# A change to a kernel

A Trainium2 kernel in raw Bass. Each change is traced through the code before it is run; then its result is given, and at the end why.

## The inputs

From the reference program:

~~~python
kernel_name = 'mk_cond_seq_d4_seqx_r8_6aba9f'
~~~

The reference program's inputs, by name, type and shape:

~~~text
x: float32 [2, 512, 128]
itok_B_0_15: int32 [2]
condB_theta: float32 [2]
condB_phi: float32 [2]
itok_B_34_63: int32 [2]
fside_Bx16xSxS_0: float32 [2, 16, 512, 512]
itok_B_6_14: int32 [2]
mask_Bx1xSxS_bk0: bool [2, 1, 512, 512]
L0_cond_down_W: float32 [32, 128]
L0_cond_down_b: float32 [32]
L0_cond_up_W: float32 [128, 32]
L0_cond_up_b: float32 [128]
L0_cond_expert_W: float32 [16, 32, 32]
L0_cond_expert_b: float32 [16, 32]
L0_cond_domain_emb: float32 [16, 32]
L0_cond_ln_gamma: float32 [128]
L0_cond_ln_beta: float32 [128]
L2_cond_W_ada: float32 [128, 256]
L2_cond_b_ada: float32 [256]
L2_cond_Wq: float32 [128, 128]
L2_cond_bq: float32 [128]
L2_cond_Wk: float32 [128, 128]
L2_cond_bk: float32 [128]
L2_cond_Wv: float32 [128, 128]
L2_cond_bv: float32 [128]
L2_cond_Wo: float32 [128, 128]
L2_cond_bo: float32 [128]
L2_cond_W1: float32 [128, 512]
L2_cond_b1: float32 [512]
L2_cond_W2: float32 [512, 128]
L2_cond_b2: float32 [128]
L2_cond_g2: float32 [128]
L2_cond_beta2: float32 [128]
L3_cond_ln_g: float32 [128]
L3_cond_ln_b: float32 [128]
L3_cond_subj_emb: float32 [32, 64]
L3_cond_hyp_w1: float32 [64, 128]
L3_cond_hyp_b1: float32 [128]
L3_cond_hyp_w2: float32 [128, 128]
L3_cond_hyp_b2: float32 [128]
L3_cond_sty_w1: float32 [128, 64]
L3_cond_sty_b1: float32 [64]
L3_cond_sty_w2: float32 [64, 256]
L3_cond_sty_b2: float32 [256]
L3_cond_router_w: float32 [128, 8]
L3_cond_exp_w1: float32 [8, 128, 512]
L3_cond_exp_b1: float32 [8, 512]
L3_cond_exp_w2: float32 [8, 512, 128]
L3_cond_exp_b2: float32 [8, 128]
~~~

## The kernel

This version passes the check below. Parts that the changes do not touch are left out, as marked.

~~~python
import math
from contextlib import ExitStack
import numpy as np
import concourse.bass as bass
from concourse import mybir
from concourse.alu_op_type import AluOpType as ALU
F32 = mybir.dt.float32
BF16 = mybir.dt.bfloat16
F32R = mybir.dt.float32r
I32 = mybir.dt.int32
U8 = mybir.dt.uint8
ACT = mybir.ActivationFunctionType
AX_X = mybir.AxisListType.X
P = 128
B, S, D = 2, 512, 128
TOK = B * S
NT = TOK // P
QT = S // P
A = 32
E0 = 16
NH, DH = 16, 8
HG = 4
NG = B * NH // HG
FF = 512
FT = FF // P
NE = 8
SUBJ, SE = 32, 64
VW = DH + 1
PARTS = 3
PRODUCTS = 8
UNITS = NG * QT
RING = 6
LAG = 5
LN_EPS = 1e-5
MASKED = -1e30
ROUND = 1.5 * 2.0 ** 23
TWO_PI = (6.28125, 0.00193500518798828125, 2 * math.pi - 6.28125 - 0.00193500518798828125)
PI_BELOW = 3.1415925
EARLY = (("ident", P), ("freq", 1), ("iota16", E0), ("row", 1), ("down", A))
LATE = (("w_ada", 2 * D), ("b_ada", 2), ("wq", D), ("wk", D), ("wv", D), ("wo", D), ("bq", 1), ("bk", 1),
        ("g2", 1), ("beta2", 1), ("ln_g", 1), ("ln_b", 1), ("router", NE), ("hyp_w2", D), ("hyp_b1", 1),
        ("hyp_b2", 1), ("sty_w1", D // 2), ("sty_b2", 2), ("b1", FT), ("exp_b1", NE * FT), ("w1", FF), ("w2", FF))
PACK32 = (("expert_w", E0 * A), ("expert_b", E0), ("emb", E0), ("down_b", 1), ("subj", SE), ("eye", A))
PACK64 = (("hyp_w1", D), ("sty_b1", 1), ("sty_w2", 2 * D))
ROWS = (("gamma", D), ("beta", D), ("bv", D), ("bo", D), ("b2", D))
(TURN_CTX0, TURN_CTX1, TURN_BACK, PROJECT, TURN_H, FF1_0, FF1_1, FF1_2, FF1_3, FF2, TURN_H3, ROUTE, TURN_GATES,
 GATED_BIAS) = STEPS = range(14)
FINISH_AT = (43, 45, 47, 49, 53, 56, 58, 60, 62, 64, 67, 69)
POOL_RESTS = (2, 3)
FINISH = {at: step for step, at in enumerate(FINISH_AT)}
def width(columns):
    return sum(n for _, n in columns)
def columns_of(tile, columns):
    out, at = {}, 0
    for name, n in columns:
        out[name] = tile[:, at:at + n]
        at += n
    return out
def build(nc, x_t, early_d, late_d, pack32_d, up_d, pack64_d, rows_d, ids_d, ang_d, bias_d, mask_d,
          w1_d, w2_d, eb2_d, out_d):
    with ExitStack() as ctx:
        def sb(name, shape, dt=F32):
            return ctx.enter_context(nc.sbuf_tensor(name, shape, dt))
        def sem(name):
            return ctx.enter_context(nc.semaphore(name))
        def sems(name, n=B):
            return [sem(f"{name}{i}") for i in range(n)]
        bank = [ctx.enter_context(nc.psum_tensor(f"bank{i}", [P, 512], F32)) for i in range(8)]
        score_ps, turned_ps, ctx_ps, aux_ps = bank[0:4], bank[4:6], bank[6], bank[7]
        q_dram = nc.dram_tensor("q_parts", (B, PRODUCTS, D, S), BF16).ap()
        k_dram = nc.dram_tensor("k_parts", (B, PRODUCTS, D, S), BF16).ap()
# ... lines 72 to 84 left out
        k_st = sb("k_st", [P, NH // HG, 2, S], BF16)
        v_all = sb("v_all", [P, NG, QT, HG, VW])
        v_st = sb("v_st", [P, 2, QT, HG, 32])
        mask = sb("mask", [P, NT, S], U8)
        mask_bf = sb("mask_bf", [P, QT, S], BF16)
        diag_masked = sb("diag_masked", [P, P], BF16)
        ctx_t = sb("ctx_t", [P, NH // HG, S])
        row_max = sb("row_max", [P, RING * HG])
        all_masked = sb("all_masked", [P, 3, NT])
        xt = sb("xt", [P, TOK])
        xn = sb("xn", [P, NT, D])
# ... lines 96 to 119 left out
        with ExitStack() as scope:
            def shared(name, shape, dt=F32):
                return scope.enter_context(nc.sbuf_tensor(name, shape, dt))
# ... lines 123 to 147 left out
        def rounded(ap):
            return ap.bitcast(F32R)
# ... lines 150 to 190 left out
        def wait(eng, semaphore, value):
            if value > 0:
                eng.wait_ge(semaphore, value)
        def chained(eng, semaphore):
            count = [0]
            def link(instruction):
                count[0] += 1
                instruction.then_inc(semaphore, 1)
                eng.wait_ge(semaphore, count[0])
            return link
        def half(b):
            return slice(QT * b, QT * b + QT)
        def tokens(b):
            return slice(S * b, S * b + S)
        def seeded_by_vector(unit, j):
            if j == 2:
                return unit % 2 == 1 if unit < UNITS // B else 2 * unit >= FINISH_AT[TURN_H]
            return j == 0
        def seeded_by_tensor(unit, j):
            return j == 3 and unit >= UNITS // B
# ... lines 211 to 220 left out
        def _(sp):
# ... lines 222 to 230 left out
            def load_bias(unit):
                group, tile, slot = unit // QT, unit % QT, unit % RING
                sp.dma_start(ring[:, slot, :, :],
                             bias_d[group, :, tile * P:(tile + 1) * P, :].rearrange("h p k -> p h k")
                             ).then_inc(bias_in[slot], 16)
            def write_parts(b):
                for level, arrived in enumerate((part_hi, part_mid, part_lo)):
                    for kind, dram in enumerate((q_dram, k_dram)):
                        sp.wait_ge(arrived, 2 * b + kind + 1)
                        rows_of = (range(PARTS * level, min(PARTS * level + PARTS, PRODUCTS)) if kind == 0
                                   else range(level, PRODUCTS, PARTS))
                        dest = dram[b, rows_of.start:rows_of.stop:rows_of.step]
                        source = parts[b][:, kind, level:level + 1, :].to_broadcast([P, len(rows_of), S])
                        sp.dma_start(dest.rearrange("r d s -> d r s"), source).then_inc(stacks_out[b], 16)
            def load_stack(group):
                b, g = group // (NH // HG), group % (NH // HG)
                for stack, dram in ((q_st, q_dram), (k_st, k_dram)):
                    source = dram[b].rearrange("r (g h c t) s -> g h r c (t s)", g=NH // HG, h=2, c=DH)
                    for h in range(2):
                        sp.dma_start(stack[64 * h:64 * h + 64, g, :, :].rearrange("p t s -> p (t s)"),
                                     source[g, h]).then_inc(stack_in[g], 16)
# ... lines 252 to 262 left out
            for u in range(RING, UNITS):
# ... lines 264 to 266 left out
                if (u + RING) % QT == 0 and NH // HG <= group < NG:
                    sp.wait_ge(qk_done, HG * QT * (group - NH // HG + 1))
                    load_stack(group)
            sp.wait_ge(pv_done, QT * (NG - 1))
            for e in range(NE):
                sp.dma_start(w_e[:, e, 0, :], w1_d[e]).then_inc(experts_in[e], 16)
# ... lines 273 to 279 left out
        def _(pool):
# ... lines 281 to 287 left out
            link(pool.tensor_scalar(trig_k, trig_x, 1 / (2 * math.pi), ROUND, ALU.mult, ALU.add))
            link(pool.tensor_scalar(trig_k, trig_k, ROUND, 0.0, ALU.subtract, ALU.add))
            for part in TWO_PI:
                link(pool.tensor_scalar(trig[:, 0:6], trig_k, -part, 0.0, ALU.mult, ALU.add))
                link(pool.tensor_tensor(trig_x, trig_x, trig[:, 0:6], ALU.add))
            link(pool.tensor_scalar(trig_x, trig_x, PI_BELOW, -PI_BELOW, ALU.min, ALU.max))
            link(pool.tensor_scalar(trig_k, trig_x, 0.0, 2.0, ALU.max, ALU.mult))
            link(pool.tensor_tensor(trig_k, trig_x, trig_k, ALU.subtract))
            link(pool.tensor_scalar(trig_k, trig_k, math.pi / 2, 0.0, ALU.add, ALU.add))
            link(pool.tensor_copy(trig[0:SE, 0:2], trig_x[0:SE, 0:2]))
# ... lines 298 to 303 left out
            def quads(ap):
                return ap.rearrange("p (i q e) -> p i q e", q=2, e=2)
# ... lines 306 to 320 left out
            def inverse_root(b, n):
                pool.wait_ge(var_ready[b], n + 1)
                pool.tensor_tensor(rstd[:, half(b)], rstd[:, half(b)], minus_half[:, :], ALU.pow
                                   ).then_inc(rstd_ready[b], 1)
            def swap(b):
                pool.wait_ge(norm_ready[b], 1)
                z = zn[:, half(b), :].rearrange("p t (i e) -> p t i e", e=2)
                o = swapped[:, half(b), :].rearrange("p t (i e) -> p t i e", e=2)
                w = rot_b[:, b:b + 1, :].to_broadcast([P, QT, D]).rearrange("p t (i e) -> p t i e", e=2)
                for e in range(2):
                    last = pool.tensor_tensor(o[:, :, :, e], z[:, :, :, 1 - e], w[:, :, :, e], ALU.mult)
                last.then_inc(swap_done, 1)
# ... lines 333 to 338 left out
            pool.wait_ge(in_mask, 16)
            pool.tensor_scalar(diag_masked[:, :], ident, MASKED, 0.0, ALU.mult, ALU.add)
            pool.tensor_copy(mask_bf[:, :, :], mask[:, half(1), :]).then_inc(mask_bf_ready, 1)
            def shift(unit, j):
                slot, n = unit % RING, (unit % RING) * HG + j
                pool.wait_ge(sum_done, HG * unit + j + 1)
                pool.tensor_scalar(ring[:, slot, j, :], ring[:, slot, j, :], -1.0, row_max[:, n:n + 1],
                                   ALU.mult, ALU.add).then_inc(shift_done, 1)
            def finish(b, step):
                if step in (PROJECT, FF2):
                    inverse_root(b, 2 if step == PROJECT else 3)
                if step == TURN_H3:
                    pool.wait_ge(t_var[b], 1)
                    pool.tensor_tensor(t_coef[:, 0, b:b + 1], t_coef[:, 0, b:b + 1], minus_half[:, 0:1], ALU.pow
                                       ).then_inc(t_rstd[b], 1)
            for s in range(UNITS + LAG):
                for j in range(HG):
                    if s < UNITS:
                        shift(s, j)
                    if j % 2 and 2 * s + j // 2 - 1 in FINISH:
                        finish(0, FINISH[2 * s + j // 2 - 1])
            def rests(e):
                for layer in range(2):
                    pool.wait_ge(w_hi_ready, 2 * e + layer + 1)
                    pool.tensor_tensor(rounded(w_rest[:, e, layer, :]), w_e[:, e, layer, :], w_hi[:, e, layer, :],
                                       ALU.subtract).then_inc(w_ready, 1)
            rests(0)
            rests(1)
            for c in range(B * NE):
                for f in POOL_RESTS:
                    pool.wait_ge(hid_hi_ready, c * FT + f + 1)
                    pool.tensor_tensor(rounded(hid_rest[:, c % 2, f, :]), hid[:, c % 2, f, :],
                                       hid_hi[:, c % 2, f, :], ALU.subtract).then_inc(pool_hid_ready, 1)
                if c + 2 < NE:
                    rests(c + 2)
                for step in STEPS[2 * c:2 * c + 2]:
                    finish(1, step)
        @block.scalar
        def _(act):
            act.dma_start(ids_i[:, :], ids_d.partition_broadcast(P)).then_inc(in_ids, 16)
            act.dma_start(angles[:, :], ang_d.partition_broadcast(P)).then_inc(in_angles, 16)
            act.dma_start(pack32[:, :], pack32_d).then_inc(in_p32, 16)
            act.wait_ge(in_p32, 16)
            for b in range(B):
                act.wait_ge(down_done, b + 1)
                act.activation(ad_h[:, tokens(b)], bank[b][0:A, :], ACT.Gelu, bias=W32["down_b"]
                               ).then_inc(gelu_ready, 1)
            act.wait_ge(trig_ready, 1)
            act.activation(trig, trig, ACT.Sin).then_inc(sin_done, 1)
            act.wait_ge(sin_done, 1)
            act.activation(silu_e, trig[:, 0:2], ACT.Exp, scale=-1.0).then_inc(silu_exp_done, 1)
            def root(b, n):
                act.wait_ge(var_ready[b], n + 1)
                act.activation(rstd[:, half(b)], rstd[:, half(b)], ACT.Sqrt).then_inc(rstd_ready[b], 1)
# ... lines 393 to 406 left out
            def affine(b):
                act.wait_ge(turned[b], 1)
                act.wait_ge(ada_ready, 1)
                act.activation(xt[:, tokens(b)], bank[(0, 4)[b]][:, :], ACT.Identity, bias=ada[:, 2 + b:3 + b],
                               scale=ada[:, b:b + 1]).then_inc(affine_done[b], 1)
            def split(b, level, arrived, done):
                for kind in range(2):
                    act.wait_ge(arrived, 2 * b + kind + 1)
                    act.activation(parts[b][:, kind, level, :], qk_f[b][:, 2 * kind + level, :], ACT.Copy
                                   ).then_inc(done, 1)
# ... lines 417 to 429 left out
            def seed(unit, j):
                if unit == 0:
                    act.wait_ge(primed, 1)
                    act.wait_ge(in_mask, 16)
                else:
                    act.wait_ge(sum_done, HG * (unit - 1) + j + 1)
                act.activation(score_ps[j][:, :], mask[:, unit // (NG // B * QT) * QT + unit % QT, :], ACT.Copy,
                               scale=MASKED).then_inc(seeded[j], 1)
            def exp(unit, j):
                group, qt = unit // QT, unit % QT
                if qt == 0 and j == 0:
                    wait(act, pv_done, QT * (group - 1))
                if unit == QT and j == 0:
                    act.wait_ge(stacks_out[1], 16 * 2 * PARTS)
                act.wait_ge(tr_done, HG * unit + j + 1)
                act.activation(probs[:, group % 2, j, :, qt * P:(qt + 1) * P],
                               turned_ps[j % 2][:, :].rearrange("p (k q) -> p k q", k=QT),
                               ACT.Exp, scale=-1.0).then_inc(exp_done, 1)
            def copy_ctx(group):
                act.wait_ge(pv_done, QT * (group + 1))
                if group >= NG // B:
                    act.wait_ge(ctx_turned[0], 2)
                act.activation(ctx_t[:, group % (NG // B), :], ctx_ps[:, :], ACT.Copy).then_inc(ctx_copied, 1)
            def finish(b, step):
                if step == TURN_BACK:
                    act.wait_ge(ctx_back[b], 1)
                    wait(act, wo_done[0], b)
                    act.activation(ctx_nt[:, :], aux_ps[:, :], ACT.Copy).then_inc(ctx_back_copied[b], 1)
                if step in (TURN_H, TURN_H3):
                    scale, offset = (L["g2"], L["beta2"]) if step == TURN_H else (L["ln_g"], L["ln_b"])
                    act.wait_ge(turned[b], 2 if step == TURN_H else 3)
                    act.activation(h_t[:, :], aux_ps[:, :], ACT.Identity, bias=offset, scale=scale
                                   ).then_inc(affine_done[b], 1)
                if step in (FF1_0, FF1_1, FF1_2, FF1_3):
                    f = step - FF1_0
                    act.wait_ge(ff1_done[b], f + 1)
                    wait(act, ff_ready[b], f - 1)
                    act.activation(ff_g[:, f % 2, :], aux_ps[:, :], ACT.Tanh, bias=b1_tanh[:, f:f + 1], scale=0.851)
                    wait(act, ff2_done[0], b)
                    act.activation(ff_a[:, f, :], aux_ps[:, :], ACT.Identity, bias=b1_half[:, f:f + 1], scale=0.5
                                   ).then_inc(ff_half[b], 1)
                if step == ROUTE:
                    act.wait_ge(route_in[b], 1)
                    act.wait_ge(tr_done, HG * UNITS)
                    act.activation(rounded(h3_parts[:, b, 0, :]), h3_t[:, tokens(b)], ACT.Copy).then_inc(h3_hi[b], 1)
                    act.wait_ge(logit_max[b], 1)
                    act.activation(route[:, 1, half(b), :], route[:, 0, half(b), :], ACT.Exp).then_inc(logit_exp[b], 1)
                if step == TURN_GATES:
                    act.wait_ge(comb_t_ready[b], 1)
                    wait(act, gate_done, NE * b)
                    act.activation(rounded(gates[:, 0, :]), comb_t[:, tokens(b)], ACT.Copy).then_inc(gates_hi[b], 1)
            for j in range(HG):
                if not seeded_by_vector(0, j):
                    seed(0, j)
            for s in range(UNITS + LAG):
                if s % QT == 1 and s >= 2 * QT:
                    copy_ctx(s // QT - 2)
                for j in range(HG):
                    if 1 <= s <= UNITS:
                        exp(s - 1, j)
                    if s + 1 < UNITS and not seeded_by_vector(s + 1, j) and not seeded_by_tensor(s + 1, j):
                        seed(s + 1, j)
                    if j % 2 and 2 * s + j // 2 - 1 in FINISH:
                        finish(0, FINISH[2 * s + j // 2 - 1])
                if s % QT == 2 and s // QT < NG:
                    group = s // QT
                    wait(act, pv_done, QT * (group - 1))
                    act.wait_ge(v_ready, group // (NG // B) + 1)
                    act.wait_ge(v_pad, 1)
                    act.activation(v_st[:, group % 2, :, :, 0:VW].rearrange("p k h c -> p (k h) c"),
                                   v_all[:, group, :, :, :].rearrange("p k h c -> p (k h) c"),
                                   ACT.Copy).then_inc(v_staged, 1)
            copy_ctx(NG - 1)
            def high_parts(e):
                act.wait_ge(experts_in[e], 32)
                act.wait_ge(pv_done, QT * NG)
                for layer in range(2):
                    act.activation(rounded(w_hi[:, e, layer, :]), w_e[:, e, layer, :], ACT.Copy
                                   ).then_inc(w_hi_ready, 1)
            def copy_gate(c):
                act.wait_ge(gate_done, c + 1)
                wait(act, hid_gated, (c - 1) * FT)
                act.activation(gate[:, c % 2, :], bank[6][:, :], ACT.Copy).then_inc(gate_copied, 1)
            def hidden(c):
                for f in range(FT):
                    act.wait_ge(hid_gated, c * FT + f + 1)
                    if f in POOL_RESTS:
                        act.activation(hid[:, c % 2, f, :], hid[:, c % 2, f, :], ACT.Relu).then_inc(hid_relu, 1)
                        act.wait_ge(hid_relu, c * len(POOL_RESTS) + POOL_RESTS.index(f) + 1)
                    act.activation(rounded(hid_hi[:, c % 2, f, :]), hid[:, c % 2, f, :], ACT.Relu
                                   ).then_inc(hid_hi_ready, 1)
            def copy_y(b):
                act.wait_ge(down_e_done, NE * (b + 1))
                wait(act, y_turned[0], b)
                act.activation(y_t[:, :], bank[4 + b][:, :], ACT.Copy).then_inc(y_copied[b], 1)
            high_parts(0)
            high_parts(1)
            for step in STEPS[len(FINISH_AT):]:
                finish(0, step)
            copy_gate(0)
            for c in range(B * NE):
                if c + 2 < NE:
                    high_parts(c + 2)
                if c + 1 < B * NE:
                    copy_gate(c + 1)
                hidden(c)
                if c == NE:
                    copy_y(0)
                for step in STEPS[2 * c:2 * c + 2]:
                    finish(1, step)
            copy_y(1)
        @block.tensor
        def _(pe):
            def turn(b, dest):
                for t in range(QT):
                    last = pe.transpose(dest[:, t * P:(t + 1) * P], zn[:, QT * b + t, :], ident)
                last.then_inc(turned[b], 1)
            pe.wait_ge(in_early, 16)
# ... lines 548 to 619 left out
            def turn_scores(unit, j):
                pe.wait_ge(shift_done, HG * unit + j + 1)
                wait(pe, exp_done, HG * unit + j - 1)
                for k in range(QT):
                    last = pe.transpose(turned_ps[j % 2][:, k * P:(k + 1) * P],
                                        ring[:, unit % RING, j, k * P:(k + 1) * P], ident)
                last.then_inc(tr_done, 1)
            def values(group, k):
                if k == 0:
                    pe.wait_ge(exp_done, HG * QT * (group + 1))
                    pe.wait_ge(v_staged, group + 1)
                    wait(pe, ctx_copied, group)
                for j in range(HG):
                    last = pe.matmul(ctx_ps[32 * j:32 * j + 32, :], v_st[:, group % 2, k, j, :],
                                     probs[:, group % 2, j, k, :], start=(k == 0), stop=(k == QT - 1))
                last.then_inc(pv_done, 1)
            def finish(b, step):
                if step in (TURN_CTX0, TURN_CTX1):
                    part = step - TURN_CTX0
                    pe.wait_ge(ctx_copied, NG // B * (b + 1))
                    wait(pe, ctx_scaled[b], part)
                    wait(pe, base_added[0], b)
                    kept = ident.rearrange("p (h c) -> p h c", c=32)[:, :, 0:VW]
                    for t in range(2):
                        at = (2 * part + t) * P
                        for g in range(NH // HG):
                            to = (t * (NH // HG) + g) * HG * VW
                            last = pe.matmul(aux_ps[:, to:to + HG * VW].rearrange("p (h c) -> p h c", c=VW),
                                             ctx_t[:, g, at:at + P], kept, start=True, stop=True)
                    last.then_inc(ctx_turned[b], 1)
                if step == TURN_BACK:
                    pe.wait_ge(ctx_scaled[b], 2)
                    for t in range(QT):
                        last = pe.transpose(aux_ps[:, t * P:(t + 1) * P], ctx_n[:, t, :], ident)
                    last.then_inc(ctx_back[b], 1)
                if step == PROJECT:
                    pe.wait_ge(ctx_back_copied[b], 1)
                    for t in range(QT):
                        at, dest = (QT * b + t) * P, aux_ps[:, t * P:(t + 1) * P]
                        pe.matmul(dest, xt[:, at:at + P], ident, start=True, stop=False)
                        last = pe.matmul(dest, ctx_nt[:, t * P:(t + 1) * P], L["wo"], start=False, stop=True)
                    last.then_inc(wo_done[b], 1)
                if step in (TURN_H, TURN_H3):
                    pe.wait_ge(norm_ready[b], 3 if step == TURN_H else 4)
                    turn(b, aux_ps)
                if step in (FF1_0, FF1_1, FF1_2, FF1_3):
                    f = step - FF1_0
                    pe.wait_ge(affine_done[b], 2)
                    wait(pe, ff_half[b], f)
                    pe.matmul(aux_ps[:, :], L["w1"][:, f * P:(f + 1) * P], h_t[:, :], start=True, stop=True
                              ).then_inc(ff1_done[b], 1)
                if step == FF2:
                    pe.wait_ge(ff_ready[b], FT)
                    for t in range(QT):
                        for f in range(FT):
                            last = pe.matmul(aux_ps[:, t * P:(t + 1) * P], ff_a[:, f, t * P:(t + 1) * P],
                                             L["w2"][:, f * P:(f + 1) * P], start=(f == 0), stop=(f == FT - 1))
                    last.then_inc(ff2_done[b], 1)
                if step == ROUTE:
                    pe.wait_ge(route_in[b], 1)
                    for t in range(QT):
                        last = pe.matmul(aux_ps[:, t * NE:(t + 1) * NE], h3_t[:, (QT * b + t) * P:(QT * b + t + 1) * P],
                                         L["router"], start=True, stop=True)
                    last.then_inc(logits_done[b], 1)
                if step == TURN_GATES:
                    pe.wait_ge(comb_ready[b], 1)
                    for t in range(QT):
                        last = pe.transpose(aux_ps[0:NE, t * P:(t + 1) * P], route[:, 11, QT * b + t, :], ident)
                    last.then_inc(comb_turned[b], 1)
                if step == GATED_BIAS:
                    pe.wait_ge(comb_t_ready[b], 1)
                    pe.wait_ge(in_eb2, 16)
                    for t in range(QT):
                        last = pe.matmul(aux_ps[:, t * P:(t + 1) * P], comb_t[:, (QT * b + t) * P:(QT * b + t + 1) * P],
                                         eb2[:, :], start=True, stop=True)
                    last.then_inc(eb2_done[b], 1)
            pe.wait_ge(qk_float, 4)
            pe.wait_ge(v_ready, 2)
            for s in range(UNITS + LAG):
                for j in (0, 2):
                    if s < UNITS:
                        score(s, j)
                        score(s, j + 1)
                    if 1 <= s <= UNITS:
                        turn_scores(s - 1, j)
                        turn_scores(s - 1, j + 1)
                    if j == 2 and s >= LAG:
                        values((s - LAG) // QT, (s - LAG) % QT)
                    if 2 * s + j // 2 in FINISH:
                        finish(0, FINISH[2 * s + j // 2])
            def product(out, w, w_rest, x, x_rest, first, last):
                pe.matmul(out, rounded(w), rounded(x), start=first, stop=False)
                pe.matmul(out, rounded(w_rest), rounded(x), start=False, stop=False)
                return pe.matmul(out, rounded(w), rounded(x_rest), start=False, stop=last)
            def spread_gates(c):
                b, e = c // NE, c % NE
                pe.wait_ge(gates_ready[b], 1)
                pe.wait_ge(eight_ready, 1)
                wait(pe, gate_copied, c)
                row = rounded(eight[:, e:e + 1]).to_broadcast([NE, P])
                pe.matmul(bank[6][:, :], row, rounded(gates[:, 0, :]), start=True, stop=False)
                pe.matmul(bank[6][:, :], row, rounded(gates[:, 1, :]), start=False, stop=True).then_inc(gate_done, 1)
            def layer1(c):
                b, e = c // NE, c % NE
                pe.wait_ge(h3_ready[b], 1)
                pe.wait_ge(w_ready, 2 * e + 1)
                if c == 0:
                    pe.wait_ge(sum_done, HG * UNITS)
                for f in range(FT):
                    wait(pe, hid_gated, (c - 1) * FT + f + 1)
                    cols = slice(f * P, (f + 1) * P)
                    product(bank[f][:, :], w_hi[:, e, 0, cols], w_rest[:, e, 0, cols], h3_parts[:, b, 0, :],
                            h3_parts[:, b, 1, :], True, True).then_inc(up_e_done, 1)
            def layer2(c):
                b, e = c // NE, c % NE
                pe.wait_ge(w_ready, 2 * e + 2)
                for f in range(FT):
                    if f in POOL_RESTS:
                        pe.wait_ge(pool_hid_ready, c * len(POOL_RESTS) + POOL_RESTS.index(f) + 1)
                    else:
                        pe.wait_ge(hid_ready, c * (FT - len(POOL_RESTS)) + f + 1)
                    cols = slice(f * P, (f + 1) * P)
                    last = product(bank[4 + b][:, :], w_hi[:, e, 1, cols], w_rest[:, e, 1, cols], hid_hi[:, c % 2, f, :],
                                   hid_rest[:, c % 2, f, :], e == 0 and f == 0, e == NE - 1 and f == FT - 1)
                last.then_inc(down_e_done, 1)
            def turn_out(b):
                pe.wait_ge(y_copied[b], 1)
                for t in range(QT):
                    last = pe.transpose(bank[4 + b][:, t * P:(t + 1) * P], y_t[:, t * P:(t + 1) * P], ident)
                last.then_inc(y_turned[b], 1)
            layer1(0)
            finish(0, TURN_GATES)
            spread_gates(0)
            finish(0, GATED_BIAS)
            pe.wait_ge(exp_done, HG * UNITS)
            spread_gates(1)
            for c in range(B * NE):
                if c + 1 == NE:
                    spread_gates(NE)
                if c + 1 < B * NE:
                    layer1(c + 1)
                if c + 2 < B * NE and c + 2 != NE:
                    spread_gates(c + 2)
                if c == NE:
                    turn_out(0)
                for step in STEPS[2 * c:2 * c + 1]:
                    finish(1, step)
                layer2(c)
                for step in STEPS[2 * c + 1:2 * c + 2]:
                    finish(1, step)
            turn_out(1)
        @block.vector
        def _(dve):
# ... lines 773 to 777 left out
            dve.tensor_copy(trig_x[:, 2:6], angles[:, :]).then_inc(ids_ready, 1)
            link(dve.tensor_scalar(dom, id_f[:, 0:2], 0.0, float(E0 - 1), ALU.max, ALU.min))
            link(dve.tensor_tensor(valid, dom, id_f[:, 0:2], ALU.is_equal))
            dve.wait_ge(in_early, 16)
            dve.wait_ge(in_p32, 16)
            for b in range(B):
                link(dve.tensor_scalar(hot[:, b, :], C["iota16"][0:A, :], dom[0:A, b:b + 1], None, ALU.is_equal))
                link(dve.tensor_tensor(sel_prod[:, b, :, :],
                                       W32["expert_w"].rearrange("a (o e) -> a o e", e=E0),
                                       hot[:, b:b + 1, :].to_broadcast([A, A, E0]), ALU.mult))
                link(dve.tensor_reduce(sel_w[:, b, :], sel_prod[:, b, :, :], AX_X, ALU.add))
                link(dve.tensor_tensor(sel_w[:, b, :], sel_w[:, b, :], W32["eye"], ALU.subtract))
                dve.scalar_tensor_tensor(sel_w[:, b, :], sel_w[:, b, :], valid[0:A, b:b + 1], W32["eye"],
                                         ALU.mult, ALU.add).then_inc(sel_ready, 1)
                dve.tensor_tensor(hot_prod[:, 2 * b, :], W32["expert_b"], hot[:, b, :], ALU.mult)
                link(dve.tensor_tensor(hot_prod[:, 2 * b + 1, :], W32["emb"], hot[:, b, :], ALU.mult))
                link(dve.tensor_reduce(emb_b[:, 2 * b:2 * b + 2], hot_prod[:, 2 * b:2 * b + 2, :], AX_X, ALU.add))
                link(dve.scalar_tensor_tensor(emb_b[:, 2 * b:2 * b + 1], emb_b[:, 2 * b:2 * b + 1],
                                              valid[0:A, b:b + 1], emb_b[:, 2 * b + 1:2 * b + 2],
                                              ALU.mult, ALU.add))
            link(dve.tensor_scalar(wrap, id_f[:, 4:6], 0.0, float(SUBJ), ALU.is_lt, ALU.mult))
            link(dve.tensor_tensor(style_cmp, id_f[:, 4:6], wrap, ALU.add))
            link(dve.tensor_scalar(style_cmp, style_cmp, 0.0, float(SUBJ - 1), ALU.max, ALU.min))
            dve.tensor_scalar(style_hot, style_cmp, C["row"], None, ALU.is_equal).then_inc(hyp_in, 1)
            def expert_out(b):
                dve.wait_ge(expert_done, b + 1)
                dve.tensor_scalar(ad_e[0:A, tokens(b)], bank[2 + b][0:A, :], emb_b[:, 2 * b:2 * b + 1],
                                  None, ALU.add).then_inc(expert_ready, 1)
            def moments_of(b, source=xn[:, :, :], first=0):
                for t in range(QT * b, QT * b + QT):
                    last = dve.bn_stats(stats[:, t, :], source[:, t - QT * b + first, :])
                link(last)
                for t in range(QT * b, QT * b + QT):
                    last = dve.bn_aggr(moments[:, t, :], stats[:, t, :])
                link(last)
                dve.tensor_scalar(rstd[:, half(b)], moments[:, half(b), 1], LN_EPS, None, ALU.add
                                  ).then_inc(var_ready[b], 1)
            def normalise(b, n):
                dve.wait_ge(rstd_ready[b], n + 1)
                if n < 2:
                    link(dve.reciprocal(rstd[:, half(b)], rstd[:, half(b)]))
                for t in range(QT * b, QT * b + QT):
                    source = tiles_of(bank[4 + b])[:, t - QT * b, :] if n == 0 else xn[:, t, :]
                    last = dve.tensor_scalar(zn[:, t, :], source, moments[:, t, 0:1], rstd[:, t:t + 1],
                                             ALU.subtract, ALU.mult)
                last.then_inc(norm_ready[b], 1)
            def tiles_of(ps):
                return ps[:, :].rearrange("p (t d) -> p t d", t=QT)
            def adapter_out(b):
                dve.wait_ge(up_done, b + 1)
                moments_of(b, tiles_of(bank[4 + b]))
            def rotate(b):
                dve.wait_ge(norm_ready[b], 1)
                dve.wait_ge(rot_ready, b + 1)
                link(dve.tensor_tensor(xn[:, half(b), :], zn[:, half(b), :],
                                       rot_a[:, b:b + 1, :].to_broadcast([P, QT, D]), ALU.mult))
                link(dve.tensor_tensor(xn[:, half(b), :], xn[:, half(b), :],
                                       rot_c[:, b:b + 1, :].to_broadcast([P, QT, D]), ALU.add))
                dve.wait_ge(swap_done, b + 1)
                link(dve.tensor_tensor(xn[:, half(b), :], xn[:, half(b), :], swapped[:, half(b), :], ALU.add))
                moments_of(b, first=QT * b)
            def q_and_k(b):
                for kind, (bias, scale) in enumerate(((L["bq"], 1 / math.sqrt(DH)), (L["bk"], 1.0))):
                    dve.wait_ge(qk_proj, 2 * b + kind + 1)
                    dve.tensor_scalar(qk_f[b][:, 2 * kind, :], bank[((2, 3), (5, 6))[b][kind]][:, :], bias, scale,
                                      ALU.add, ALU.mult).then_inc(qk_float, 1)
            def split(b, level, arrived, done):
                for kind in range(2):
                    dve.wait_ge(arrived, 2 * b + kind + 1)
                    dest = parts[b][:, kind, 2, :] if level else qk_f[b][:, 2 * kind + 1, :]
                    dve.tensor_tensor(dest, qk_f[b][:, 2 * kind + level, :], parts[b][:, kind, level, :],
                                      ALU.subtract).then_inc(done, 1)
            def values_of(b):
                dve.wait_ge(v_pad, 2)
                dve.wait_ge(v_proj, b + 1)
                for k in range(QT):
                    last = dve.tensor_tensor(
                        v_all[:, (NH // HG) * b:(NH // HG) * (b + 1), k, :, 0:DH],
                        bank[(1, 7)[b]][:, k * P:(k + 1) * P].rearrange("p (g h c) -> p g h c", g=NH // HG, h=HG),
                        R["bv"].rearrange("p (g h c) -> p g h c", g=NH // HG, h=HG), ALU.add)
                last.then_inc(v_ready, 1)
# ... lines 859 to 888 left out
            def seed(unit, j):
                if unit == 0:
                    dve.wait_ge(primed, 1)
                    dve.wait_ge(in_mask, 16)
                else:
                    dve.wait_ge(sum_done, HG * (unit - 1) + j + 1)
                dve.tensor_scalar(score_ps[j][:, :], mask[:, unit // (NG // B * QT) * QT + unit % QT, :], MASKED, None,
                                  ALU.mult).then_inc(seeded[j], 1)
            def add_bias(unit, j):
                slot, n = unit % RING, (unit % RING) * HG + j
                if j == 0:
                    dve.wait_ge(bias_in[slot], 16 * (unit // RING + 1))
                dve.wait_ge(qk_done, HG * unit + j + 1)
                dve.tensor_tensor_reduce(ring[:, slot, j, :], score_ps[j][:, :], ring[:, slot, j, :], 1.0,
                                         -3.0e38, ALU.add, ALU.max, row_max[:, n:n + 1]).then_inc(sum_done, 1)
            def rt(b, i):
                return route[:, i, half(b), :]
            def tok(b, i):
                return token[:, i, half(b)]
            def per_token(ap):
                return ap.unsqueeze(2).to_broadcast([P, QT, NE])
            logits = aux_ps[:, 0:QT * NE].rearrange("p (t e) -> p t e", e=NE)
            def top_two(b):
# ... lines 912 to 917 left out
                for i in range(2):
                    top, first = tok(b, 2 + i), tok(b, 4 + i)
                    equal, key, hot_e = rt(b, 3 + 4 * i), rt(b, 4 + 4 * i), rt(b, 5 + 4 * i)
                    link(dve.tensor_reduce(top, left, AX_X, ALU.max))
                    link(dve.tensor_tensor(equal, left, per_token(top), ALU.is_equal))
                    link(dve.scalar_tensor_tensor(key, equal, 100.0, order, ALU.mult, ALU.subtract))
                    link(dve.tensor_reduce(first, key, AX_X, ALU.max))
                    link(dve.tensor_tensor(hot_e, key, per_token(first), ALU.is_equal))
                    if i == 0:
# ... lines 927 to 932 left out
                dve.tensor_tensor(rt(b, 11), rt(b, 10), per_token(tok(b, 6)), ALU.mult).then_inc(comb_ready[b], 1)
            def finish(b, step):
                residual = xn[:, half(b), :]
                if step in (TURN_CTX0, TURN_CTX1):
                    part = step - TURN_CTX0
                    dve.wait_ge(ctx_turned[b], part + 1)
                    t0 = 2 * part
                    context = aux_ps[:, 0:2 * NH * VW].rearrange("p (h c) -> p h c", c=VW)
                    r = ctx_r[:, :, :].rearrange("p t h -> p (t h)")
                    link(dve.reciprocal(r, context[:, :, DH]))
                    link(dve.tensor_tensor(ctx_r[:, :, :], ctx_r[:, :, :],
                                           all_masked[:, 2, QT * b + t0:QT * b + t0 + 2].unsqueeze(2)
                                           .to_broadcast([P, 2, NH]), ALU.add))
                    link(dve.tensor_tensor(ctx_n[:, t0:t0 + 2, :].rearrange("p t (h c) -> p (t h) c", c=DH),
                                           context[:, :, 0:DH], r.unsqueeze(2).to_broadcast([P, 2 * NH, DH]),
                                           ALU.mult))
                    dve.tensor_copy(small[:, 54:55], ctx_r[:, 0, 0:1]).then_inc(ctx_scaled[b], 1)
                if step == PROJECT:
                    dve.wait_ge(wo_done[b], 1)
                    link(dve.tensor_tensor(residual, tiles_of(aux_ps), R["bo"].unsqueeze(1).to_broadcast([P, QT, D]),
                                           ALU.add))
                    moments_of(b, first=QT * b)
                if step == FF2:
                    dve.wait_ge(ff2_done[b], 1)
                    link(dve.tensor_tensor(residual, tiles_of(aux_ps), residual, ALU.add))
                    moments_of(b, first=QT * b)
                if step == ROUTE:
                    dve.wait_ge(logits_done[b], 1)
                    link(dve.tensor_reduce(tok(b, 0), logits, AX_X, ALU.max))
                    dve.tensor_tensor(rt(b, 0), logits, per_token(tok(b, 0)), ALU.subtract).then_inc(logit_max[b], 1)
                if step == TURN_GATES:
                    dve.wait_ge(comb_turned[b], 1)
                    dve.tensor_copy(comb_t[:, tokens(b)], aux_ps[0:NE, :]).then_inc(comb_t_ready[b], 1)
                if step == GATED_BIAS:
                    dve.wait_ge(eb2_done[b], 1)
                    dve.tensor_tensor(residual, tiles_of(aux_ps), residual, ALU.add).then_inc(base_added[b], 1)
            def settle(b, step):
# ... lines 970 to 982 left out
                if step == TURN_H3:
                    dve.wait_ge(affine_done[b], 3)
                    link(dve.bn_stats(t_stats[:, b, :], h_t[:, :]))
                    link(dve.bn_aggr(t_mom[:, b, :], t_stats[:, b, :]))
                    dve.tensor_scalar(t_coef[:, 0, b:b + 1], t_mom[:, b, 1:2], 1e-8, None, ALU.add
                                      ).then_inc(t_var[b], 1)
                    dve.wait_ge(t_rstd[b], 1)
                    link(dve.tensor_tensor(t_coef[:, 1, b:b + 1], t_coef[:, 0, b:b + 1], gam[:, b:b + 1], ALU.mult))
                    link(dve.tensor_tensor(t_coef[:, 2, b:b + 1], t_coef[:, 1, b:b + 1], t_mom[:, b, 0:1], ALU.mult))
                    link(dve.tensor_tensor(t_coef[:, 3, b:b + 1], bet[:, b:b + 1], t_coef[:, 2, b:b + 1],
                                           ALU.subtract))
                    dve.tensor_scalar(h3_t[:, tokens(b)], h_t[:, :], t_coef[:, 1, b:b + 1], t_coef[:, 3, b:b + 1],
                                      ALU.mult, ALU.add).then_inc(route_in[b], 1)
                if step == ROUTE:
                    dve.wait_ge(h3_hi[b], 1)
                    dve.tensor_tensor(rounded(h3_parts[:, b, 1, :]), h3_t[:, tokens(b)], h3_parts[:, b, 0, :],
                                      ALU.subtract).then_inc(h3_ready[b], 1)
                    top_two(b)
                if step == TURN_GATES:
                    dve.wait_ge(gates_hi[b], 1)
                    dve.tensor_tensor(rounded(gates[:, 1, :]), comb_t[:, tokens(b)], gates[:, 0, :], ALU.subtract
                                      ).then_inc(gates_ready[b], 1)
            seed(0, 0)
            for s in range(UNITS + LAG):
                for j in range(HG):
                    if s < UNITS:
                        add_bias(s, j)
                        if j % 2 and s + 1 < UNITS and seeded_by_vector(s + 1, j - 1):
                            seed(s + 1, j - 1)
                    if j % 2 and 2 * s + j // 2 - 1 in FINISH:
                        finish(0, FINISH[2 * s + j // 2 - 1])
                    if j % 2 and 2 * s + j // 2 - 2 in FINISH:
                        settle(0, FINISH[2 * s + j // 2 - 2])
                if s == NT + 1:
                    dve.tensor_copy(rounded(eight[:, :]), ident[0:NE, 0:NE]).then_inc(eight_ready, 1)
                if s < NT:
                    link(dve.tensor_reduce(all_masked[:, 0, s:s + 1], mask[:, s, :], AX_X, ALU.min))
                if s == NT:
                    link(dve.tensor_scalar(all_masked[:, 1, :], all_masked[:, 0, :], -1.0, 1.0, ALU.mult, ALU.add))
                    link(dve.reciprocal(all_masked[:, 2, :], all_masked[:, 1, :]))
                    link(dve.tensor_scalar(all_masked[:, 2, :], all_masked[:, 2, :], 0.0, None, ALU.mult))
                    dve.wait_ge(softplus_done, 1)
                    link(dve.tensor_scalar(gam, gam, 0.0, 1e-8, ALU.max, ALU.add))
                    link(dve.tensor_tensor(gam, gam, soft_l, ALU.add))
            for step in STEPS[len(FINISH_AT):]:
                finish(0, step)
                settle(0, step)
            def gated(c, f):
                dve.wait_ge(up_e_done, c * FT + f + 1)
                if f == 0:
                    dve.wait_ge(gate_copied, c + 1)
                    wait(dve, down_e_done, c - 1)
                dve.scalar_tensor_tensor(hid[:, c % 2, f, :], bank[f][:, :],
                                         L["exp_b1"][:, (c % NE) * FT + f:(c % NE) * FT + f + 1],
                                         gate[:, c % 2, :], ALU.add, ALU.mult).then_inc(hid_gated, 1)
            def rest(c, f):
                dve.wait_ge(hid_hi_ready, c * FT + f + 1)
                dve.scalar_tensor_tensor(rounded(hid_rest[:, c % 2, f, :]), hid[:, c % 2, f, :], 0.0,
                                         hid_hi[:, c % 2, f, :], ALU.max, ALU.subtract).then_inc(hid_ready, 1)
            def add_y(b):
                dve.wait_ge(base_added[b], 1)
                dve.wait_ge(y_turned[b], 1)
                dve.tensor_tensor(xn[:, half(b), :], tiles_of(bank[4 + b]), xn[:, half(b), :], ALU.add
                                  ).then_inc(y_added[b], 1)
            for f in range(FT):
                gated(0, f)
            for c in range(B * NE):
# ... lines 1050 to 1054 left out
                for step in STEPS[2 * c:2 * c + 1]:
                    finish(1, step)
                    settle(1, step)
                if c + 1 < B * NE:
                    for f in range(FT):
                        gated(c + 1, f)
                for step in STEPS[2 * c + 1:2 * c + 2]:
                    finish(1, step)
                    settle(1, step)
            add_y(1)
def kernel(**inputs):
    import concourse.bacc as bacc
    from concourse.bass_utils import run_bass_kernel_spmd
    def arr(name):
        return np.ascontiguousarray(np.asarray(inputs[name]))
    def l0(name):
        return arr("L0_cond_" + name)
    def l2(name):
        return arr("L2_cond_" + name)
    def l3(name):
        return arr("L3_cond_" + name)
    def pack(columns, parts):
        out = [parts[name].reshape(parts[name].shape[0], -1) for name, _ in columns]
        assert [p.shape[1] for p in out] == [n for _, n in columns]
        return np.ascontiguousarray(np.concatenate(out, axis=1), dtype=np.float32)
# ... lines 1080 to 1083 left out
    early = pack(EARLY, {
        "ident": np.eye(P, dtype=f32), "freq": np.concatenate([freq, freq])[:, None],
        "iota16": np.tile(np.arange(E0, dtype=f32), (P, 1)), "row": np.arange(P, dtype=f32)[:, None],
        "down": l0("down_W").T})
    def stacked(columns):
        return columns.reshape(-1, NH // HG, 2, 2, DH).transpose(0, 1, 3, 4, 2).reshape(-1, D)
    late = pack(LATE, {
        "w_ada": l2("W_ada"), "b_ada": l2("b_ada").reshape(2, D).T, "wq": stacked(l2("Wq")), "wk": stacked(l2("Wk")),
        "wv": l2("Wv"), "wo": l2("Wo"), "bq": stacked(l2("bq")).T, "bk": stacked(l2("bk")).T,
        "g2": l2("g2")[:, None], "beta2": l2("beta2")[:, None], "ln_g": l3("ln_g")[:, None],
        "ln_b": l3("ln_b")[:, None], "router": l3("router_w"), "hyp_w2": l3("hyp_w2"),
        "hyp_b1": l3("hyp_b1")[:, None], "hyp_b2": l3("hyp_b2")[:, None], "sty_w1": l3("sty_w1"),
        "sty_b2": l3("sty_b2").reshape(2, D).T, "b1": l2("b1").reshape(FT, P).T,
        "exp_b1": l3("exp_b1").reshape(NE * FT, P).T, "w1": l2("W1"),
        "w2": l2("W2").reshape(FT, P, D).transpose(1, 0, 2)})
    pack32 = pack(PACK32, {
        "expert_w": l0("expert_W").transpose(2, 1, 0), "expert_b": l0("expert_b").T,
        "emb": l0("domain_emb").T, "down_b": l0("down_b")[:, None], "subj": l3("subj_emb"),
        "eye": np.eye(A, dtype=f32)})
    pack64 = pack(PACK64, {"hyp_w1": l3("hyp_w1"), "sty_b1": l3("sty_b1")[:, None], "sty_w2": l3("sty_w2")})
    rows = np.concatenate([l0("ln_gamma"), l0("ln_beta"), l2("bv"), l2("bo"), l2("b2")])
    arrays = {
        "x_t": np.ascontiguousarray(x.T), "early": early, "late": late, "pack32": pack32,
        "up": np.concatenate([l0("up_W").T, l0("up_b")[None, :]]), "pack64": pack64, "rows": rows,
        "ids": np.concatenate([arr("itok_B_0_15"), arr("itok_B_34_63"), arr("itok_B_6_14")]),
        "ang": np.concatenate([arr("condB_theta"), arr("condB_phi")]),
# ... lines 1110 to 1114 left out
    args = [nc.dram_tensor(f"in_{n}", a.shape, mybir.dt.from_np(a.dtype), kind="ExternalInput").ap()
            for n, a in arrays.items()]
    args.append(nc.dram_tensor("out", (B, S, D), F32, kind="ExternalOutput").ap())
# ... lines 1118 to 1121 left out
~~~

## The check

Each version is built for the chip and then run in the instruction-level simulator with its race detector on. The run must end, and the outputs must be finite and agree with the reference within bounds. A version can fail by a data race, a semaphore race, a deadlock, NaN or inf, wrong values, a read of memory that it has not written, or a refusal by the build. The simulator fills memory that was never written with NaN and refuses most reads of bytes that still belong to an earlier tile.

## Change 1, to the kernel above

~~~diff
--- before.py
+++ after.py
@@ -8,7 +8,7 @@
 BF16 = mybir.dt.bfloat16
 F32R = mybir.dt.float32r
 I32 = mybir.dt.int32
-U8 = mybir.dt.uint8
+U8, U16 = mybir.dt.uint8, mybir.dt.uint16
 ACT = mybir.ActivationFunctionType
 AX_X = mybir.AxisListType.X
 P = 128
@@ -45,7 +45,8 @@
 ROWS = (("gamma", D), ("beta", D), ("bv", D), ("bo", D), ("b2", D))
 (TURN_CTX0, TURN_CTX1, TURN_BACK, PROJECT, TURN_H, FF1_0, FF1_1, FF1_2, FF1_3, FF2, TURN_H3, ROUTE, TURN_GATES,
  GATED_BIAS) = STEPS = range(14)
-FINISH_AT = (43, 45, 47, 49, 53, 56, 58, 60, 62, 64, 67, 69)
+FINISH_AT = (43, 45, 47, 49, 53, 56, 58, 60, 62, 64, 68, 73)
+AHEAD = 4
 POOL_RESTS = (2, 3)
 FINISH = {at: step for step, at in enumerate(FINISH_AT)}
 def width(columns):
@@ -351,7 +352,7 @@
                     pool.wait_ge(t_var[b], 1)
                     pool.tensor_tensor(t_coef[:, 0, b:b + 1], t_coef[:, 0, b:b + 1], minus_half[:, 0:1], ALU.pow
                                        ).then_inc(t_rstd[b], 1)
-            for s in range(UNITS + LAG):
+            for s in range(UNITS + LAG + 2):
                 for j in range(HG):
                     if s < UNITS:
                         shift(s, j)
@@ -362,15 +363,15 @@
                     pool.wait_ge(w_hi_ready, 2 * e + layer + 1)
                     pool.tensor_tensor(rounded(w_rest[:, e, layer, :]), w_e[:, e, layer, :], w_hi[:, e, layer, :],
                                        ALU.subtract).then_inc(w_ready, 1)
-            rests(0)
-            rests(1)
+            for e in range(AHEAD):
+                rests(e)
             for c in range(B * NE):
                 for f in POOL_RESTS:
                     pool.wait_ge(hid_hi_ready, c * FT + f + 1)
                     pool.tensor_tensor(rounded(hid_rest[:, c % 2, f, :]), hid[:, c % 2, f, :],
                                        hid_hi[:, c % 2, f, :], ALU.subtract).then_inc(pool_hid_ready, 1)
-                if c + 2 < NE:
-                    rests(c + 2)
+                if c + AHEAD < NE:
+                    rests(c + AHEAD)
                 for step in STEPS[2 * c:2 * c + 2]:
                     finish(1, step)
         @block.scalar
@@ -481,7 +482,7 @@
             for j in range(HG):
                 if not seeded_by_vector(0, j):
                     seed(0, j)
-            for s in range(UNITS + LAG):
+            for s in range(UNITS + LAG + 2):
                 if s % QT == 1 and s >= 2 * QT:
                     copy_ctx(s // QT - 2)
                 for j in range(HG):
@@ -499,7 +500,6 @@
                     act.activation(v_st[:, group % 2, :, :, 0:VW].rearrange("p k h c -> p (k h) c"),
                                    v_all[:, group, :, :, :].rearrange("p k h c -> p (k h) c"),
                                    ACT.Copy).then_inc(v_staged, 1)
-            copy_ctx(NG - 1)
             def high_parts(e):
                 act.wait_ge(experts_in[e], 32)
                 act.wait_ge(pv_done, QT * NG)
@@ -522,14 +522,14 @@
                 act.wait_ge(down_e_done, NE * (b + 1))
                 wait(act, y_turned[0], b)
                 act.activation(y_t[:, :], bank[4 + b][:, :], ACT.Copy).then_inc(y_copied[b], 1)
-            high_parts(0)
-            high_parts(1)
+            for e in range(AHEAD):
+                high_parts(e)
             for step in STEPS[len(FINISH_AT):]:
                 finish(0, step)
             copy_gate(0)
             for c in range(B * NE):
-                if c + 2 < NE:
-                    high_parts(c + 2)
+                if c + AHEAD < NE:
+                    high_parts(c + AHEAD)
                 if c + 1 < B * NE:
                     copy_gate(c + 1)
                 hidden(c)
@@ -747,8 +747,8 @@
                 for t in range(QT):
                     last = pe.transpose(bank[4 + b][:, t * P:(t + 1) * P], y_t[:, t * P:(t + 1) * P], ident)
                 last.then_inc(y_turned[b], 1)
+            finish(0, TURN_GATES)
             layer1(0)
-            finish(0, TURN_GATES)
             spread_gates(0)
             finish(0, GATED_BIAS)
             pe.wait_ge(exp_done, HG * UNITS)
@@ -1003,7 +1003,7 @@
                     dve.tensor_tensor(rounded(gates[:, 1, :]), comb_t[:, tokens(b)], gates[:, 0, :], ALU.subtract
                                       ).then_inc(gates_ready[b], 1)
             seed(0, 0)
-            for s in range(UNITS + LAG):
+            for s in range(UNITS + LAG + 2):
                 for j in range(HG):
                     if s < UNITS:
                         add_bias(s, j)
@@ -1016,9 +1016,9 @@
                 if s == NT + 1:
                     dve.tensor_copy(rounded(eight[:, :]), ident[0:NE, 0:NE]).then_inc(eight_ready, 1)
                 if s < NT:
-                    link(dve.tensor_reduce(all_masked[:, 0, s:s + 1], mask[:, s, :], AX_X, ALU.min))
+                    link(dve.tensor_reduce(all_masked[:, 0, s:s + 1], mask[:, s, :].bitcast(U16), AX_X, ALU.min))
                 if s == NT:
-                    link(dve.tensor_scalar(all_masked[:, 1, :], all_masked[:, 0, :], -1.0, 1.0, ALU.mult, ALU.add))
+                    link(dve.tensor_scalar(all_masked[:, 1, :], all_masked[:, 0, :], 257.0, None, ALU.subtract))
                     link(dve.reciprocal(all_masked[:, 2, :], all_masked[:, 1, :]))
                     link(dve.tensor_scalar(all_masked[:, 2, :], all_masked[:, 2, :], 0.0, None, ALU.mult))
                     dve.wait_ge(softplus_done, 1)
~~~

### Trace

1. Hunks in order.
- Names: `U16` is added beside `U8`.
- `FINISH_AT` moves TURN_H3 from 67 to 68 and ROUTE from 69 to 73; `AHEAD = 4` is new.
- Pool: step loop grows to `UNITS + LAG + 2`; `rests` runs four experts ahead instead of two (`w_e`, `w_hi`, `w_rest`, `w_hi_ready`, `w_ready`).
- Scalar: the same loop growth; the trailing `copy_ctx(NG - 1)` is removed; `high_parts` runs four ahead (`experts_in`, `pv_done`).
- Tensor: `finish(0, TURN_GATES)` goes before `layer1(0)` (bank 7 against banks 0 to 3).
- Vector: the loop grows; the mask minimum is read as `U16`; `all_masked[:, 1, :]` becomes the minimum minus 257.

2. Loop bounds. `UNITS` = 8 * 4 = 32 and `LAG` = 5, so the tensor loop has s = 0..36 and fires a step at `2 * s + j // 2` with j in (0, 2). Position 73 is s=36, j=2, its last slot. Position 68 is s=34, j=0. Both are reached.
On the other engines `2 * s + j // 2 - 1` = 73 gives s=37, j=1. The old range ended at 36, so the growth is needed; the new range ends at 38. `settle` uses `- 2`: 73 falls at s=37, j=3. Every position is issued once on each engine.

3. Do the extra trips s=37, 38 do anything else? On scalar, `exp` needs s <= 32 and `seed` needs s+1 < 32. The `v_st` staging needs `s % QT == 2 and s // QT < NG`; s=38 has 38 // 4 = 9, not below 8. `copy_ctx` needs `s % QT == 1`: s=33 gives group 6, s=37 gives 9 - 2 = 7 = NG - 1. That replaces the removed call, so `ctx_copied` still reaches 8 exactly once per group. On Vector and Pool, `add_bias` and `shift` need s < 32, and the s==NT, s==NT+1 branches are long past.

4. Can `copy_ctx(7)` at s=37 block? It waits `pv_done` >= 32 and `ctx_turned[0]` >= 2. The tensor engine issues `values(7, 3)` at s=36, j=2, ahead of `finish(0, ROUTE)` in that same trip. `values(7, 0)` at s=33 waits `exp_done` 128, and exp of unit 31 is at scalar s=32. TURN_CTX for batch 0 was at 43 and 45. No cycle.

5. The moved steps. FF2 at 64 is Vector `finish` at s=32, j=3, and its `settle` at s=33, j=1 (body partly left out). The tensor engine asks `norm_ready[0]` >= 4 at position 68, later than before. Scalar TURN_H3 is s=34, j=3 on `turned[0]` >= 3; Pool's `t_rstd` is in the same slot. Vector settles TURN_H3 at 70, s=35, j=1: waits `affine_done` 3, increments `t_var`, waits `t_rstd`, then `route_in`. The tensor engine reaches ROUTE at 73 and waits `route_in`.
Scalar ROUTE at s=37 waits `route_in`, `tr_done` 128, increments `h3_hi`, then waits `logit_max`. Vector at s=37, j=1 waits `logits_done`, increments `logit_max`, and at j=3 waits `h3_hi`. The producers precede the waits on each queue.

6. Does bank 7 lose an order by the gap 68 to 73? Between them no other printed step uses `aux_ps`. TURN_H3's transposes are read by scalar before `affine_done` 3, which precedes `route_in`, which the ROUTE matmul waits on. The order holds.

7. TURN_GATES before `layer1(0)`: does `comb_ready[0]` depend on layer 1? It comes from `top_two`, called in `settle(0, ROUTE)` after `h3_ready` (part of `top_two` is left out). Its printed inputs are the router logits and exponent, whose producers are `finish` steps that do not use `up_e_done`. So the transposes run, overwriting logits in bank 7 that Vector consumed before `logit_max`, hence before `comb_ready`. Vector copies with `comb_turned` and increments `comb_t_ready`.
`layer1(0)` keeps its own waits: `h3_ready`, `w_ready` >= 1, `sum_done` 128. The last protects banks 0 to 3 from the Vector score reads. `GATED_BIAS` waits `comb_t_ready` before rewriting bank 7.

8. `spread_gates(0)` writes bank 6, the old context bank. It waits `gates_ready[0]`, which needs scalar's `gates_hi` copy, queued behind `copy_ctx(7)`. The Trainium skill's PSUM page says ScalarE and VectorE queues are strict FIFO; semaphore updates on engine instructions fire on completion. The context read precedes this chain, and `copy_ctx` is now earlier than before. The order is the same one or stronger.

9. Four experts ahead: scalar issues `high_parts(0..3)`, each waiting `experts_in[e]` 32 and `pv_done` 32. The sync queue loads `w_e[:, e, 0, :]` after `pv_done` 28, in a printed loop over all `NE` experts; the second layer's transfer is in the left-out remainder. `w_e`, `w_hi` and `w_rest` are indexed by e directly, not modulo a slot, so an early write for one expert does not land on another expert's slot.
Could shared storage still hold attention data? `pv_done` 32 is after `values(7,3)`, which needed all 128 exponents, hence all turned scores, shifts, sums and seeds. That same guard covered experts 0 and 1. The allocation lines are left out; batch 1 needs `h_t`, `ff_a`, `xt` and the like after expert writes in any order, so the earlier order gives those no new overlap.

10. Counts: scalar emits `w_hi_ready` 1..8, then experts 4..7 at c=0..3, reaching 16. Pool `rests(e)` waits 2e+1 and 2e+2 in the same order and raises `w_ready` likewise. Middle trip c=2: scalar does expert 6, Pool expert 6 after its hidden rests. `c + AHEAD < NE` stops at c=3, expert 7. The tensor engine at `layer1(7)` waits 15 and `layer2(7)` waits 16. All are met.

11. Can the longer prologue deadlock? Scalar needs only sync loads and `pv_done`; Pool `rests(0..3)` needs scalar; `layer1(0)` needs `w_ready` 1. `copy_gate(0)` then needs `gate_done` 1 from `spread_gates(0)`, after `layer1(0)`. Scalar's TURN_GATES sits between and needs `comb_t_ready`, now available before layer 1. At c=0 scalar does expert 4, `copy_gate(1)` and `hidden(0)`; Pool waits `hid_hi_ready` 3 before `rests(4)`. No loop of waits closes.

12. The mask as U16: `mask[:, s, :]` has 512 contiguous bytes, so the view has 256 two-byte elements; a row starts at 512*s, which is even. Values are 0 or 1 per byte if the mask is boolean (packing line left out), giving pairs 0, 1, 256, 257. The minimum is 257 exactly when all bytes are 1. The Trainium skill's Vector page says integers are converted to fp32, exact below 2^24.
Minus 257 gives 0 for an all-masked row and -1, -256 or -257 otherwise. The reciprocal times 0 gives NaN for 0 and -0 otherwise, as the old 1 - min gave NaN or +0. Adding -0 to `ctx_r` alters nothing. The `257.0, None, ALU.subtract` form has one operator, like other printed calls; `link` orders each step.

13. Is the size-changing bitcast legal? The operand is in SBUF, unit step, even length and aligned to two bytes within the tensor; the output is fp32. It stays within the row. The builder's handling of the width change is the only residual uncertainty.

14. Weighing: no fault follows from the printed lines. The riskiest new access is the early `w_hi`/`w_rest` write for experts 2 and 3, closed by `act.wait_ge(pv_done, QT * NG)` and the indexing by e. The early gate transpose is closed by `pe.wait_ge(comb_ready[b], 1)`. The forecast is a pass.

Verdict before the run: it passes the check (chance of passing: 87 in 100).

### Result

The version passed the check.

## Why change 1 passed

A near version deadlocked:

~~~text
DeadlockException: Deadlock detected!
simulate(): machine quiescent with 64 timeline(s) still parked — deadlock:
  core 0 I-1180: parked on SemWait { wait: SyncWait { sync_type: semaphore, id: 210, ant_name: Some("route_in0"), wait_mode: sem_ge_imm, wait_value: Some(1), wait_reg: None }, receive_overhead_ns: 4 }
  core 0 I-199: parked on SemWait { wait: SyncWait { sync_type: semaphore, id: 240, ant_name: Some("y_added0"), wait_mode: sem_ge_imm, wait_value: Some(1), wait_reg: None }, receive_overhead_ns: 0 }
[cut]
~~~

From that version to this one (the hunks that bear on the fault; 10 others are left out):

~~~diff
--- before.py
+++ after.py
@@ -46,5 +46,6 @@
 (TURN_CTX0, TURN_CTX1, TURN_BACK, PROJECT, TURN_H, FF1_0, FF1_1, FF1_2, FF1_3, FF2, TURN_H3, ROUTE, TURN_GATES,
  GATED_BIAS) = STEPS = range(14)
-FINISH_AT = (43, 45, 47, 49, 52, 54, 56, 58, 60, 63, 66, 67)
+FINISH_AT = (43, 45, 47, 49, 53, 56, 58, 60, 62, 64, 68, 73)
+AHEAD = 4
 POOL_RESTS = (2, 3)
 FINISH = {at: step for step, at in enumerate(FINISH_AT)}
~~~

The easiest place to break is the spacing of `FINISH_AT`, because Vector runs `finish` for a position one half-trip after the tensor engine and `settle` two after. Within one slot `finish` stands before `settle`.

Here TURN_H3 is 68 and ROUTE 73. Vector settles TURN_H3 at s=35, j=1, where `.then_inc(route_in[b], 1)` fires, and reaches `finish(0, ROUTE)` at s=37, j=1. `dve.wait_ge(logits_done[b], 1)` therefore stands behind the increment that the tensor engine's ROUTE needs. The earlier kernel's 67 and 69 also kept that order.

The near version has `66, 67`. Both Vector calls then fall at s=34, j=1: `finish(0, ROUTE)` waits for `logits_done[0]` before `settle(0, TURN_H3)` can raise `route_in[0]`. The tensor engine, at s=33, j=2, waits for `route_in[0]` before it computes the logits. Neither moves. The message shows a wait parked on `route_in0` >= 1; `y_added0` is likely a later victim. The Vector wait is not in the printed part of the message, and scalar's ROUTE also waits on `route_in[0]`, so which engine I-1180 belongs to is not shown.

The deciding rule comes from the code: ROUTE must be at least two positions after TURN_H3.

On a chip. No chip run of this version is shown, and a pass in the simulator leaves that open.

The trace in hindsight. The forecast was right. Step 5 decided it: it placed Vector's `route_in` increment at s=35, j=1 and its `logits_done` wait at s=37, j=1. It did not say that `finish` precedes `settle` inside one slot, the detail that sinks `66, 67`, and step 14 ranked other places as riskier. Steps 7, 9 and 12 rest partly on left-out lines: the `top_two` body, the storage allocation and the mask packing. The result settles step 13's doubt about the width-changing `bitcast(U16)`, for the build and simulator only.

To carry over. When a change retimes steps run by several engines at fixed offsets, work out each engine's slot and, where two calls share a slot, their order; here a gap of one between TURN_H3 and ROUTE puts Vector's wait ahead of the increment it depends on.
